# Causal attention scaled by a capacity-limited mixture-of-experts gate, plus residual

A Trainium2 kernel in raw Bass, and a series of changes to it. Each change is traced through the code, then its result is given.

The kernel walks 32 tiles of 128 tokens, in two sequences of 16, through causal attention, with 8 experts run after tile 27 and tiles 28 to 31 finished last. Each tile's scores come in chunks of up to 512 keys: the tensor engine makes scores and value products, the scalar engine takes exponentials and fp16 high halves, and the vector engine makes low halves and normalises the result. The probabilities of a chunk are turned into `pT` either by tensor-engine transposes (`turn`) or, where `by_dma` says so, by a DMA transpose from a `p_rows` buffer on the sync queue (`chunk_turn`). The sync queue also moves groups of `x` through the two `xg` buffers and loads expert weights, while the GpSimd engine fetches and combines expert rows. Every engine runs its own queue, and counted semaphores such as `pT_lo`, `pT_in`, `pv_full` and `x_in` order them.

## The inputs

The reference program's inputs, by name, type and shape:

~~~text
L0_attn_x: float32 [2, 2048, 256]
L0_attn_W_qk: float32 [256, 256]
L0_attn_W_v: float32 [256, 256]
L0_attn_alibi_slope: float32 [1]
L0_ffn_Wr: float32 [256, 8]
L0_ffn_W1: float32 [8, 256, 1024]
L0_ffn_W2: float32 [8, 1024, 256]
~~~

## The kernel

This version passes the check below. Parts that the changes do not touch are left out, as marked.

~~~python
from contextlib import ExitStack
import concourse.bass as bass
from concourse import mybir
P = 128
B, S, D = 2, 2048, 256
E, F = 8, 1024
T = B * S
CAP = T // E
KD = D // P
NT = S // P
TILES = B * NT
GT = 4
GTOK = GT * P
NG = NT // GT
GROUPS = B * NG
NF = F // P
SJ = CAP // P
ROW = D + 8
PCOL, TCOL = 0, 1
NOWHERE = float(1 << 20)
PIECE = 512
WCOLS = KD * F
PIECES = WCOLS // PIECE
X_UP = 2.0 ** 2
ACC_DOWN = 2.0 ** -8 / X_UP
W_TOP = 14
E_TOP = 4
UNDO = 2.0 ** 8
SM_SCALE = 2.0 ** -4
P_UP = 2.0 ** 14
VCOLS = D + 2
EPS = 1e-5
HALVED = 6
PICK, SPLIT, QRY, VAL = -2, -1, 0, KD
RANK = HALVED
UNITS = HALVED + 1
LATE = GROUPS - 1
REST = TILES - GT
HB = 4
NX = 3
LEAD = 2
SPLIT_AT = {1: (0, 1), 2: (2,), 3: (3,), 4: (4,), 5: (5,), 6: (6, 7)}
MAX_AT = {2: (0, 1), 3: (2, 3), 4: (4, 5), 5: (6, 7)}
# ... lines 44 to 47 left out
ALU = mybir.AluOpType
ACT = mybir.ActivationFunctionType
AX = mybir.AxisListType
def chunks(t):
    return t % NT // GT + 1 if 0 <= t < TILES else 0
def chunk_no(t, c):
    return sum(chunks(k) for k in range(t)) + c
def chunk_blocks(t, c):
    return GT if c < chunks(t) - 1 else t % GT + 1
def key_slot(b, g):
    return g if g else b * NG
def coming(t):
    return chunks(t + 1) if t + 1 != REST else 0
def left(t):
    return chunks(t - 1) if t != REST else 0
def layer_kernel(nc, x, w_qk, w_v, slope, w_r, w_e, out, slots, rows, tops, gates):
    with ExitStack() as ctx:
        def sb(name, shape, dt=F32):
            return ctx.enter_context(nc.sbuf_tensor(name, shape, dt))
        def sem(name):
            return ctx.enter_context(nc.semaphore(name))
# ... lines 69 to 94 left out
        xnr += [backs.rearrange("p j d -> p (j d)")[:, 0:GT * ROW].rearrange("p (j r) -> p j r", j=GT)]
        halves = [xnr[k][:, :, 0:D].bitcast(F16) for k in range(NX)]
        xn_h = [halves[k][:, :, 0:D] for k in range(NX)]
        xn_l = [halves[k][:, :, D:2 * D] for k in range(NX)]
# ... lines 99 to 107 left out
        rstd = [sb(f"rstd{k}", [P, GT]) for k in range(2)]
        xT = sb("xT", [P, NG + 1, GT, 2 * KD, P], F16)
        v_h = sb("v_h", [P, NG + 1, GT, VCOLS], F16)
        even = sb("even", [P, 4 * KD])
        v_l = sb("v_l", [P, NG + 1, GT, D], F16)
        qT_h = [sb(f"qT_h{k}", [P, KD, GTOK], F16) for k in range(2)]
        qT_l = [sb(f"qT_l{k}", [P, KD, GTOK], F16) for k in range(2)]
        logits = sb("logits", [P, 2, GT, E])
        lmax = sb("lmax", [P, GT])
# ... lines 117 to 120 left out
        kmax = sb("kmax", [P, GT])
        chosen = sb("chosen", [P, GT, E], F16)
        counts = sb("counts", [P, GT + 1, E])
        place = sb("place", [P, GT, E])
# ... lines 125 to 136 left out
        sc = sb("sc", [P, 2, S])
        cmin = sb("cmin", [P, 2, NG])
        rmin = sb("rmin", [P, 2])
        rinv = sb("rinv", [P, 2])
        pT = sb("pT", [P, 2, NT, 2, P], F16)
        wsmall = sc[:, 1, 0:3 * KD * D].rearrange("p (a k n) -> p a k n", a=3, k=KD)
        raw = sb("raw", [P, 2, WCOLS])
        wraw = [sc, raw]
        w_h = [sb(f"w_h{k}", [P, 2, WCOLS], F16) for k in range(2)]
        w_l = [sb(f"w_l{k}", [P, 2, WCOLS], F16) for k in range(2)]
        pmax = sb("pmax", [P, 2, PIECES])
        wmax = sb("wmax", [P, 2])
# ... lines 149 to 154 left out
        ymul = [sb(f"ymul{k}", [P, 1]) for k in range(2)]
        xeT = [sb(f"xeT{k}", [P, 2 * KD, CAP], F16) for k in range(2)]
        enote = [sb(f"enote{k}", [P, SJ, ROW - D]) for k in range(2)]
        pk = [sb(f"pk{k}", [P, SJ]) for k in range(2)]
        get_idx = [sb(f"get_idx{k}", [P, SJ], U32) for k in range(2)]
        put_idx = [sb(f"put_idx{k}", [P, SJ], U32) for k in range(2)]
        hid_h = sb("hid_h", [P, HB, CAP], F16)
        hid_l = sb("hid_l", [P, HB, CAP], F16)
        gate = sb("gate", [P, SJ, D])
        wall = gate.rearrange("p j d -> p (j d)")[:, 0:2 * P]
        back = [[backs[:, j, :] for j in range(SJ)],
                [xg[j // 2].rearrange("p g d -> p (g d)")[:, j % 2 * 2 * D:(j % 2 + 1) * 2 * D] for j in range(SJ)]]
        p_rows = [sb(f"p_rows{k}", [P, GT, 2, P], F16) for k in range(2)]
        warm = sb("warm", [P, 5])
        root = sb("root", [P, GT])
        seed = [sb(f"seed{k}", [P, GT]) for k in range(2)]
        seed_sq = sb("seed_sq", [P, GT])
        seed_sqv = sb("seed_sqv", [P, GT])
        bank = [ctx.enter_context(nc.psum_tensor(f"bank{k}", [P, 512], F32)) for k in range(8)]
        sc_ps, tr_ps, pv_ps, aux = bank[0:2], bank[2:4], bank[4:6], bank[6:8]
        small_turn, small_back = bank[1][0:3, 0:P], bank[6][:, 0:3]
        x_ps = pv_ps
        w_turn, w_back = aux[0][0:2, 0:P], aux[1][:, 0:2]
        y_ps = [[bank[2 + 2 * k + j // 2][:, j % 2 * D:(j % 2 + 1) * D] for j in range(SJ)] for k in range(2)]
        x_in = [sem(f"x_in{k}") for k in range(2)]
# ... lines 180 to 229 left out
        below_made = sem("below_made")
        lexp_made = sem("lexp_made")
        chosen_made = sem("chosen_made")
        prob_set = sem("prob_set")
        slot_made = sem("slot_made")
        score_full = sem("score_full")
        score_read = sem("score_read")
        least_made = sem("least_made")
        exp_made = sem("exp_made")
        turned = sem("turned")
        pT_hi = sem("pT_hi")
        pT_lo = sem("pT_lo")
        pT_in = [sem(f"pT_in{k}") for k in range(2)]
        pv_full = sem("pv_full")
        s_made = sem("s_made")
        w_maxed = sem("w_maxed")
        w_put = sem("w_put")
        w_spread = sem("w_spread")
        w_turned = sem("w_turned")
        w_repeated = sem("w_repeated")
        w_told = sem("w_told")
        w_scaled = sem("w_scaled")
        w_hi = sem("w_hi")
        w_lo = sem("w_lo")
        idx_made = sem("idx_made")
# ... lines 255 to 270 left out
        gates_e = gates.rearrange("(e j p) d -> e p j d", p=P, j=SJ)
        last_s, last_g, last_in = so[LATE % 2], so[1 - LATE % 2], xn
        slots_e = slots.rearrange("(e j p) d -> e p j d", p=P, j=SJ)
        slots_r = slots[:, 0:D].bitcast(F16).rearrange("(e r) d -> e r d", r=CAP)
        w_k = w_e.rearrange("e k p n -> e p k n")
        block = ctx.enter_context(nc.Block())
        def score_bank(t, n):
            return aux[n % 2] if t == REST else sc_ps[n % 2]
        def least(t):
            return cmin[:, t % 2, 0:1] if chunks(t) == 1 else rmin[:, t % 2:t % 2 + 1]
        def steps(t):
            return range(max(coming(t), chunks(t), left(t)))
        def last_step(t, c):
            return c == len(steps(t)) - 1
        def by_dma(t, c):
            if t in (REST - 1, TILES - 1):
                return False
            if chunks(t) == 4:
                return c == 1 if t == NT - 1 else c in ((1, 2) if t < NT else (0, 1, 2))
            return chunks(t) == 3 and c < 2
        def turn_no(t, c):
            return sum(not by_dma(k, m) for k in range(t) for m in range(chunks(k))) + sum(not by_dma(t, m) for m in range(c))
        def dma_no(t, c):
            return chunk_no(t, c) - turn_no(t, c)
        def chunk_cols(t, c):
            return slice(c * GTOK, c * GTOK + chunk_blocks(t, c) * P)
        def turned_halves(t, c):
            at = pT[:, t % 2, c * GT:c * GT + chunk_blocks(t, c), :, :]
            return at[:, :, 0, :], at[:, :, 1, :]
        def row_halves(t, c):
            k = dma_no(t, c) % 2
            return p_rows[k][:, :, 0, :], p_rows[k][:, :, 1, :]
        def in_blocks(ap):
            return ap.rearrange("p (b t) -> p b t", t=P)
        def units_after(t, c):
            g, j = t // GT + 1, t % GT
            first, last = c == 0, last_step(t, c)
            early = {0: [(1, QRY), (1, QRY + 1)], 1: [(1, VAL), (1, VAL + 1), (0, PICK)],
                     2: [(1, VAL + 2), (1, VAL + 3)], 3: [(0, RANK)] * first, 4: [(1, PICK)] * last,
                     5: [(1, RANK)] * last, 6: [(2, QRY), (2, QRY + 1)] * first + [(2, VAL), (2, VAL + 1)] * last,
                     7: [(2, VAL + 2), (2, VAL + 3)] * last, 8: [(2, PICK)] * first + [(2, RANK)] * (c == 1),
                     NT + GT: [(NG + 1, RANK)] * first}.get(t, [])
            if g >= LATE or t < 2 * GT:
                mine = []
            elif j == 0:
                mine = [QRY, QRY + 1] * last
            elif j < GT - 1:
                mine = [VAL + 2 * j - 2, VAL + 2 * j - 1] * last
            else:
                mine = [PICK] * first + [RANK] * (last and g != NG + 1)
            later = [(n, SPLIT) for n in SPLIT_TILE if (t, c) == (SPLIT_TILE[n], 1 if chunks(t) == GT else len(steps(t)) - 1)]
            end = {REST - 8: [SPLIT] * first,
                   REST - 5: [VAL, VAL + 1] * last,
                   REST - 4: [VAL + 2, VAL + 3] * first + [PICK] * (c == 1),
                   REST - 3: [RANK] * first,
                   REST - 2: [QRY, QRY + 1] * last}.get(t, [])
            return early + [(g, n) for n in mine] + later + [(LATE, n) for n in end]
        SPLIT_TILE = {2: 3, 3: 6, 4: 10, 5: 13, 6: 15}
        STATS_TILE = {4: 3, 8: 4, 11: 5, 13: 6, 14: 7}
        FIRST_MAX, FIRST_SCALE, FIRST_SPLIT = (9, 9, 9, 9, 10, 10, 10, 11), 12, (13, 13, 13, 14, 15, 20, 21, 22)
        SECOND_MAX = (25, 25, 26, 26, 26, 27, 27, 27)
        SECOND_LOAD = 23
        FIRST_ROWS = REST - 2
        in_order = [(0, n) for n in range(RANK)]
        in_order += [(g, n) for t in range(REST) for c in steps(t) for g, n in units_after(t, c) if n >= QRY]
        in_halves = [(g, n) for g, n in in_order if n < RANK]
        def unit_no(g, n):
            return in_order.index((g, n))
        def half_no(g, n):
            return in_halves.index((g, n))
        def part(n, t, c):
            tight = len(steps(t)) - (3 if coming(t) > chunks(t) else 2)
            free = [s for s in steps(t) if s != tight]
            calm = [s for s in free if PICK not in [m for _, m in units_after(t, s)]] or free
            return [k for k in range(n) if calm[k * len(calm) // n] == c]
        def ahead_of_low(t, c):
            return 0 < c == chunks(t) < coming(t)
        def share(tiles, t, c):
            at = [q for q in range(2 * PIECES) if tiles[q] == t]
            return [at[k] for k in part(len(at), t, c)]
        def piece(q):
            return q // PIECES, slice(q % PIECES * PIECE, (q % PIECES + 1) * PIECE)
        def var_to(g):
            return 1 if g == 0 else g + 2
        def tile_rows(g, h):
            return xT[:, g, 2 * h:2 * h + 2, 0:KD, :], xT[:, g, 2 * h:2 * h + 2, KD:2 * KD, :]
        def turned_tiles(h):
            return x_ps[h][:, :].rearrange("p (j k t) -> p j k t", j=2, k=KD)
        def made_to(g):
            return g * GT + GT if g < 2 else GT + GT + g - 1
        def rows_to(g):
            return g - 1
        def turned_to(g):
            return ((g - 2) // NX + 1) * GT * 16
        def apart(eng):
            eng.sem_inc(passed, 1)
        @block.sync
        def _(sp):
# ... lines 369 to 372 left out
            def spread(e):
                sp.wait_ge(w_maxed, e + 1)
                sp.dma_start(tops[e, 0:2 * P].rearrange("(p m) -> p m", m=2), wmax[:, :]).then_inc(w_put, 16)
                sp.wait_ge(w_put, e * 16 + 16)
                sp.dma_start(wall[:, :], tops[e, 0:2 * P].partition_broadcast(P)).then_inc(w_spread, 16)
            def turn(g):
                at = key_slot(g // NG, g % NG)
                if g > NG:
                    sp.wait_ge(score_full, chunk_no(NT, 0))
                for j in range(GT):
                    sp.wait_ge(xn_lo, rows_to(g))
                    sp.dma_start_transpose(xT[:, at, j, :, :], halves[g % NX][:, j, :]).then_inc(xT_in[g % NX], 16)
# ... lines 385 to 389 left out
            def group_out(g):
                k, n = g % 2, (g // 2 + 1) * 16
                sp.wait_ge(x_in[k], n)
                sp.dma_start(out_g[g], xg[k][:, :, :]).then_inc(out_first[k], 16)
                sp.dma_start(rows_g[g][:, :, 0:D], xg[k][:, :, :]).then_inc(rows_x[k], 16)
            def group_in(g):
                k, n = g % 2, (g // 2 + 1) * 16
                sp.wait_ge(xn_made, made_to(g))
                sp.wait_ge(out_first[k], n)
                sp.wait_ge(rows_x[k], n)
                sp.dma_start(xg[k][:, :, :], x_g[g + 2]).then_inc(x_in[k], 16)
            def group_s(g):
                sp.wait_ge(s_made, g * GT + GT)
                sp.dma_start(rows_g[g][:, :, D:2 * D], so[g % 2][:, :, :]).then_inc(rows_s[g % 2], 16)
            def next_rows(e):
                k = e % 2
                if e >= 2:
                    sp.wait_ge(h_full, (e - 1) * NF)
                    sp.wait_ge(idx_made, e - 1)
                sp.dma_start(enote[k][:, :, :], slots_e[e][:, :, D:ROW]).then_inc(enote_in[k], 16)
                sp.dma_start_transpose(xeT[k][:, :, :], slots_r[e]).then_inc(xeT_in[k], 16)
            def chunk_turn(t, c):
                i = dma_no(t, c)
                sp.wait_ge(pT_lo, chunk_no(t, c) + 1)
                sp.wait_ge(pv_full, t - 1)
                sp.dma_start_transpose(pT[:, t % 2, c * GT:c * GT + GT, :, :].rearrange("p b h t -> p (b h) t"),
                                       p_rows[i % 2][:, :, :, :].rearrange("p b h t -> p (b h t)")
                                       ).then_inc(pT_in[i % 2], 16)
            def next_weights(e):
                k = e % 2
                sp.wait_ge(w_lo, (e - 1) * 2 * PIECES)
                sp.dma_start(wraw[k][:, :, :], w_k[e]).then_inc(w_in[k], 16)
            sp.wait_ge(small_in, 48)
            group_out(0)
            group_in(0)
            rows_of(0)
            for t in range(REST):
                g = t // GT
                if t % GT == 0 and g + 1 < LATE and g + 1 != NG + 1:
                    group_out(g + 1)
                if t % GT == 1:
                    if g + 1 <= NG:
                        group_in(g + 1)
                    if g:
                        group_s(g - 1)
                if t == 1:
                    rows_of(1)
                if t == 5:
                    sp.dma_start(raw[:, :, :], w_k[0]).then_inc(w_in[1], 16)
                if t == SPLIT_TILE[NG + 1]:
                    group_out(NG + 1)
                for c in steps(t):
                    if by_dma(t, c):
                        chunk_turn(t, c)
                if t == SPLIT_TILE[NG + 1]:
                    group_in(NG + 1)
                for n in (*SPLIT_TILE, LATE):
                    if t == {5: 14, LATE: REST - 8}.get(n, SPLIT_TILE.get(n)):
                        turn(n)
                if t == FIRST_SCALE - 1:
                    spread(0)
                if t == SECOND_LOAD:
                    sp.wait_ge(w_lo, 2 * PIECES)
                    sp.dma_start(raw[:, :, :], w_k[1]).then_inc(w_in[1], 16)
                if t == FIRST_ROWS:
                    for k in range(NX):
                        sp.wait_ge(slots_out[k], len(range(k, GROUPS, NX)) * GT * 16)
                    next_rows(0)
                    next_rows(1)
            spread(1)
            sp.wait_ge(turned, turn_no(REST, 0))
            sp.wait_ge(pT_lo, chunk_no(REST, 0))
            sp.dma_start(sc[:, :, :], w_k[2]).then_inc(w_in[0], 16)
            group_s(LATE - 1)
            def gates_out(e):
                sp.wait_ge(gate_made, (e + 1) * SJ + 2 * SJ)
                sp.dma_start(gates_e[e], gate[:, :, :]).then_inc(gates_put, 16)
            for e in range(E):
# ... lines 468 to 471 left out
                if e == E - 2:
                    sp.wait_ge(xn_lo, rows_to(LATE))
                    sp.dma_start(last_in[:, :, :], x_g[LATE]).then_inc(last_x, 16)
                gates_out(e)
            for t in range(REST, TILES):
                for c in steps(t):
                    if by_dma(t, c):
                        chunk_turn(t, c)
            for j in range(GT):
                if j < 2:
                    sp.wait_ge(mixed_pool, j + 1)
                else:
                    sp.wait_ge(mixed_dve, j - 1)
                sp.dma_start(out_g[LATE][:, j, :], last_s[:, j, :]).then_inc(out_last, 16)
            sp.wait_ge(out_last, GT * 16)
        @block.gpsimd
# ... lines 488 to 490 left out
            def step(ins):
                count[0] += 1
                ins.then_inc(pool_step, 1)
            def settle():
                pool.wait_ge(pool_step, count[0])
# ... lines 496 to 532 left out
            def slope_bias(cols):
                return g_.tensor_scalar(bias[:, cols], bias[:, cols], bias_mul[:, 0:1], 1.0, ALU.mult, ALU.mult)
# ... lines 535 to 602 left out
            def fetch(e, k, j):
                g_.indirect_dma_start(
                    back[k][j][:, :], None, rows[:, :],
                    bass.IndirectOffsetOnAxis(ap=get_idx[k][:, j:j + 1], axis=0)).then_inc(back_in[j], 16)
# ... lines 607 to 622 left out
            def put_landed(e):
                for j in range(SJ):
                    pool.wait_ge(out_put[j], e * 16 + 16)
                pool.sem_inc(put_over, 1)
            def expert(e, k):
                for j in range(SJ):
                    b = back[k][j]
                    pool.wait_ge(gate_made, e * SJ + j + 1 + 2 * SJ)
                    pool.wait_ge(back_in[j], e * 16 + 16)
                    g_.tensor_tensor(b[:, D:2 * D], gate[:, j, :], b[:, D:2 * D], ALU.mult).then_inc(gated, 1)
                    pool.wait_ge(gated, e * SJ + j + 1)
                    g_.tensor_tensor(b[:, 0:D], b[:, D:2 * D], b[:, 0:D], ALU.add).then_inc(done_made, 1)
                for j in range(SJ):
                    put(e, k, j)
                put_landed(e)
                if e + 1 < E:
                    pool.wait_ge(idx_made, e + 2)
                    apart(pool)
                    for j in range(SJ):
                        fetch(e + 1, 1 - k, j)
# ... lines 643 to 662 left out
        def _(dve):
            v = nc.vector
            count = [0]
            def step(ins):
                count[0] += 1
                ins.then_inc(dve_step, 1)
                dve.wait_ge(dve_step, count[0])
# ... lines 670 to 699 left out
            def turned_low(g, h):
                dve.wait_ge(xT_hi, 2 * g + h + 1)
                hi, lo = tile_rows(g, h)
                v.scalar_tensor_tensor(lo, turned_tiles(h), X_UP, hi, ALU.mult, ALU.subtract).then_inc(xT_lo, 1)
# ... lines 704 to 714 left out
            def started(ins):
                count[0] += 1
                ins.then_inc(dve_step, 1)
                return count[0]
# ... lines 719 to 825 left out
            def finish(t):
                k, g = t % 2, t // GT
                dve.wait_ge(pv_full, t + 1)
                step(v.reciprocal(rinv[:, k:k + 1], pv_ps[k][:, D:D + 1]))
                if t >= REST + 2:
                    j = t - REST
                    v.scalar_tensor_tensor(last_s[:, j, :], pv_ps[k][:, 0:D], rinv[:, k:k + 1], last_g[:, j, :],
                                           ALU.mult, ALU.mult).then_inc(s_made, 1)
                    dve.wait_ge(s_made, t + 1)
                    dve.wait_ge(last_x, 16)
                    v.tensor_tensor(last_s[:, j, :], last_s[:, j, :], last_in[:, j, :], ALU.add).then_inc(mixed_dve, 1)
                    return
                if t % GT == 0 and g >= 2:
                    dve.wait_ge(rows_s[g % 2], g // 2 * 16)
                v.tensor_scalar(so[g % 2][:, t % GT, :], pv_ps[k][:, 0:D], rinv[:, k:k + 1], value_mul[:, 0:1],
                                ALU.mult, ALU.mult).then_inc(s_made, 1)
            def largest(buf, q):
                m, cols = piece(q)
                last = v.tensor_reduce(pmax[:, m, q % PIECES:q % PIECES + 1], buf[:, m, cols], AX.X, ALU.max,
                                       apply_absolute_value=True)
                if q == 2 * PIECES - 1:
                    step(last)
                    v.tensor_reduce(wmax[:, :], pmax[:, :, :], AX.X, ALU.max).then_inc(w_maxed, 1)
# ... lines 849 to 852 left out
            def scale(e, k):
                if e < 2:
                    dve.wait_ge(w_spread, e * 16 + 16)
                    step(v.tensor_reduce(wtop[:, :], wall[:, :].rearrange("p (q m) -> p m q", m=2), AX.X, ALU.max))
                    scales(wtop[:, :], wexp[:, :], wup[k][:, :], wdn[:, :], E_TOP)
                else:
                    dve.wait_ge(w_told, e - 1)
                    scales(w_back, wexp[:, :], wup[k][:, :], wdn[:, :], E_TOP)
                v.tensor_scalar(ymul[k][:, :], wdn[:, 0:1], wdn[:, 1:2], 1.0 / X_UP, ALU.mult, ALU.mult
                                ).then_inc(w_scaled, 1)
            def split_low(buf, e, k, q):
                m, cols = piece(q)
                dve.wait_ge(w_hi, e * 2 * PIECES + q + 1)
                v.scalar_tensor_tensor(w_l[k][:, m, cols], buf[:, m, cols], wup[k][:, m:m + 1], w_h[k][:, m, cols],
                                       ALU.mult, ALU.subtract).then_inc(w_lo, 1)
# ... lines 868 to 876 left out
            def hidden(m, f):
                dve.wait_ge(h_hi, m + 1)
                v.scalar_tensor_tensor(hid_l[:, f % HB, :], sc_ps[f % 2][:, :], 0.0, hid_h[:, f % HB, :],
                                       ALU.max, ALU.subtract).then_inc(h_lo, 1)
            query_weights()
# ... lines 882 to 914 left out
            def tile(t):
                for c in steps(t):
                    if c < coming(t) and not ahead_of_low(t, c):
                        score(t + 1, c)
                    if ahead_of_low(t, c + 1):
                        score(t + 1, c + 1)
                    for g, n in units_after(t, c):
                        if n == RANK:
                            unit(g, n)
                    if (t, c) == (SPLIT_TILE[2] + 1, 0):
                        split(2)
                    if c < chunks(t):
                        low(t, c)
                    if last_step(t, c) and left(t):
                        finish(t - 1)
                    for g, n in units_after(t, c):
                        if n != RANK and (g, n) != (2, SPLIT):
                            unit(g, n)
                    between(t, c)
            def between(t, c):
                if t in STATS_TILE:
                    norm_stats(STATS_TILE[t], part(GT, t, c))
                    if last_step(t, c):
                        norm_var(STATS_TILE[t])
                for q in share(FIRST_MAX, t, c):
                    dve.wait_ge(w_in[1], 16)
                    largest(raw, q)
                if (t, c) == (FIRST_SCALE, 2):
                    scale(0, 0)
                for q in share(FIRST_SPLIT, t, c):
                    split_low(raw, 0, 0, q)
                for q in share(SECOND_MAX, t, c):
                    dve.wait_ge(w_in[1], 32)
                    largest(raw, q)
            for t in range(REST):
                tile(t)
            hidden(0, 0)
            finish(REST - 1)
            hidden(1, 1)
            def expert(e):
                k, o, more, far = e % 2, 1 - e % 2, e + 1 < E, e + 2 < E
                for f in range(NF):
                    if more or f + LEAD < NF:
                        hidden(e * NF + f + LEAD, f + LEAD)
                    if not more and f < 2:
                        score(REST, 2 * f)
                        score(REST, 2 * f + 1)
                    if f == 2:
                        take_rows(e)
                    if more:
                        if f == 0 and e:
                            repeat_top(e + 1)
                        if f == min(SPLIT_AT):
                            scale(e + 1, o)
                        for q in SPLIT_AT.get(f, ()):
                            split_low(wraw[o], e + 1, o, q)
                    if far:
                        if f == min(MAX_AT):
                            dve.wait_ge(w_in[k], e // 2 * 16 + (48 if k else 16))
                        for q in MAX_AT.get(f, ()):
                            largest(wraw[k], q)
            for e in range(E):
                expert(e)
            for t in range(REST, TILES):
                tile(t)
                if t == REST + 2:
                    dve.wait_ge(last_gates, GT * 16)
                    step(v.tensor_scalar(last_g[:, 2:GT, :], last_g[:, 2:GT, :], value_mul[:, 0:1], None, ALU.mult))
            finish(TILES - 1)
        @block.scalar
        def _(act):
            a_ = nc.scalar
            act.dma_start(wsmall[:, 1], w_v.rearrange("(k p) n -> p k n", p=P)).then_inc(small_in, 16)
            act.dma_start(xg[0][:, :, :], x_g[0]).then_inc(x_in[0], 16)
            act.wait_ge(small_in, 48)
            act.dma_start(xg[1][:, :, :], x_g[1]).then_inc(x_in[1], 16)
            act.wait_ge(consts_made, 1)
            def split(g):
                k = g % NX
                if g >= NX:
                    act.wait_ge(slots_out[k], g // NX * GT * 16)
                    if g - NX >= 2:
                        act.wait_ge(xT_in[k], turned_to(g - NX))
                act.wait_ge(xn_made, made_to(g))
                a_.activation(xn_h[k][:, :, :], xn[:, :, :], ACT.Copy, scale=X_UP).then_inc(xn_hi, 1)
            def chance(g):
                act.wait_ge(below_made, g + 1)
                a_.activation(lexp[:, :, :], below[:, :, :], ACT.Exp).then_inc(lexp_made, 1)
            def unit(g, n):
# ... lines 1004 to 1008 left out
                u = unit_no(g, n)
                a, at = aux[u % 2], key_slot(g // NG, g % NG)
                act.wait_ge(aux_full, u + 1)
                if n < VAL:
                    a_.activation(qT_h[g % 2][:, n - QRY, :], a[:, :], ACT.Copy, scale=ACC_DOWN).then_inc(hi_made, 1)
                else:
                    if g >= 2 and n == VAL:
                        act.wait_ge(below_made, g - 1)
                    a_.activation(logits[:, g % 2, n - VAL, :], a[:, D:D + E], ACT.Copy, scale=logit_mul[:, 0:1]
                                  ).then_inc(logits_made, 1)
                    a_.activation(v_h[:, at, n - VAL, 0:D], a[:, 0:D], ACT.Copy, scale=ACC_DOWN).then_inc(hi_made, 1)
            def probs(t, cs):
                k = t % 2
                act.wait_ge(least_made, t + 1)
                for c in cs:
                    cols = slice(c * GTOK, c * GTOK + chunk_blocks(t, c) * P)
                    a_.activation(sc[:, k, cols], sc[:, k, cols], ACT.Exp, bias=least(t), scale=-1.0
                                  ).then_inc(exp_made, 1)
            def high(t, c):
                n, w = chunk_no(t, c), chunk_blocks(t, c) * P
                if by_dma(t, c):
                    i = dma_no(t, c)
                    act.wait_ge(exp_made, n + 1)
                    if i >= 2:
                        act.wait_ge(pT_in[i % 2], i // 2 * 16)
                    hi, _ = row_halves(t, c)
                    p = sc[:, t % 2, chunk_cols(t, c)]
                else:
                    act.wait_ge(turned, turn_no(t, c) + 1)
                    hi, _ = turned_halves(t, c)
                    p = tr_ps[n % 2][:, 0:w]
                a_.activation(hi, in_blocks(p), ACT.Copy, scale=P_UP).then_inc(pT_hi, 1)
            def split_high(buf, e, k, q):
                m, cols = piece(q)
                act.wait_ge(w_scaled, e + 1)
                a_.activation(w_h[k][:, m, cols], buf[:, m, cols], ACT.Copy, scale=wup[k][:, m:m + 1]
                              ).then_inc(w_hi, 1)
            def hidden(m, f):
                act.wait_ge(h_full, m + 1)
                a_.activation(hid_h[:, f % HB, :], sc_ps[f % 2][:, :], ACT.Relu).then_inc(h_hi, 1)
            def small_highs():
                a_.activation(wvr_h[:, :, D:D + E], wsmall[:, 2, :, 0:E], ACT.Copy, scale=small_up[:, 2:3]
                              ).then_inc(small_hi, 1)
                for k in range(KD):
                    act.wait_ge(wv_turned, k + 1)
                    a_.activation(wvr_h[:, k, 0:D], tr_ps[k][:, 0:D], ACT.Copy, scale=small_up[:, 1:2]
                                  ).then_inc(small_hi, 1)
            def turned_high(g, h):
                act.wait_ge(x_turned, 2 * g + h + 1)
                hi, _ = tile_rows(g, h)
                a_.activation(hi, turned_tiles(h), ACT.Copy, scale=X_UP).then_inc(xT_hi, 1)
            def roots(g):
                act.wait_ge(var_made, var_to(g))
                a_.activation(root[:, :], var[g][:, :], ACT.Sqrt).then_inc(root_made, 1)
            def mean(j):
                act.wait_ge(x_in[1], 16)
                a_.activation(so[0][:, j, :], xg[1][:, j, :], ACT.Copy, scale=1.0 / D, accum_out=mv[1][:, j, 0:1]
                              ).then_inc(mean_made, 1)
            def square(j):
                act.wait_ge(mean_made, j - 1)
                a_.activation(so[1][:, j, :], xg[1][:, j, :], ACT.Square, bias=mv[1][:, j, 0:1], scale=-1.0,
                              accum_out=mv[1][:, j, 1:2]).then_inc(square_made, 1)
# ... lines 1071 to 1073 left out
            square(2)
            act.wait_ge(small_scaled, 1)
            a_.activation(wqk_h[:, :, :], wsmall[:, 0], ACT.Copy, scale=small_up[:, 0:1]).then_inc(small_hi, 1)
            mean(3)
            turned_high(0, 0)
            turned_high(0, 1)
            square(3)
            act.dma_start(slots.rearrange("(k p) r -> p k r", p=P),
                          empty[:, :].unsqueeze(1).to_broadcast([P, T // P, ROW])).then_inc(slots_empty, 16)
            small_highs()
# ... lines 1084 to 1094 left out
            def tile(t):
                for c in steps(t):
                    if c < chunks(t):
                        high(t, c)
                    if (t, c) == (REST, 1):
                        a_.activation(warm[:, 3:4], empty[:, 0:1], ACT.Exp)
                    ahead = min(coming(t), 2) if last_step(t, c) and (c or t % GT != 1) else 0
                    if ahead:
                        probs(t + 1, range(ahead))
                    for g, n in units_after(t, c):
                        if n != PICK:
                            unit(g, n)
                    for q in share(FIRST_SPLIT, t, c):
                        split_high(raw, 0, 0, q)
                    if last_step(t, c) and ahead < coming(t):
                        probs(t + 1, range(ahead, coming(t)))
                    for g, n in units_after(t, c):
                        if n == PICK:
                            chance(g)
            for t in range(REST):
                tile(t)
            act.wait_ge(consts_made, 1)
            a_.activation(warm[:, 0:1], empty[:, 0:1], ACT.Silu)
            for f in range(LEAD):
                hidden(f, f)
            def expert(e):
                k, o, more = e % 2, 1 - e % 2, e + 1 < E
                for f in range(NF):
                    if more or f + LEAD < NF:
                        hidden(e * NF + f + LEAD, f + LEAD)
                    if not more and f == 1:
                        a_.activation(warm[:, 1:2], empty[:, 0:1], ACT.Exp)
                    if not more and f in (2, 3):
                        probs(REST, range(2 * f - 4, 2 * f - 2))
                    if not more and f == 4:
                        a_.activation(warm[:, 2:3], empty[:, 0:1], ACT.Silu)
                    if more:
                        for q in SPLIT_AT.get(f, ()):
                            split_high(wraw[o], e + 1, o, q)
                act.wait_ge(idx_made, e + 1)
                if e:
                    act.wait_ge(gates_put, e * 16)
                for j in range(SJ):
                    act.wait_ge(y_full, e * (SJ // 2) + j // 2 + 1)
                    act.wait_ge(done_made, e * SJ + SJ)
                    a_.activation(gate[:, j, :], y_ps[k][j], ACT.Silu, scale=pk[k][:, j:j + 1]).then_inc(gate_made, 1)
            for e in range(E):
                expert(e)
            for t in range(REST, TILES):
                tile(t)
        @block.tensor
        def _(pe):
# ... lines 1147 to 1150 left out
            def unit(g, n):
                if n < QRY:
                    return
                u = unit_no(g, n)
                a, at = aux[u % 2], key_slot(g // NG, g % NG)
                if u >= 2:
                    pe.wait_ge(aux_read, u - 1)
                if n == (VAL if g == LATE else QRY):
                    if g < 2:
                        pe.wait_ge(xT_lo, 2 * g + 2 if g else 1)
# ... lines 1161 to 1164 left out
                if n < VAL:
                    cols = slice((n - QRY) * P, (n - QRY + 1) * P)
                    for j in [slice(0, 2), slice(2, GT)] if g == 0 else [slice(0, GT)]:
                        if g == 0 and j.start:
                            pe.wait_ge(xT_lo, 2)
                        for d in range(KD):
# ... lines 1171 to 1191 left out
            def score(t, c):
                n, m, w, g = chunk_no(t, c), chunk_blocks(t, c), chunk_blocks(t, c) * P, t // GT
                at = key_slot(t // NT, c)
                if c == 0 and t % GT == 0:
                    pe.wait_ge(aux_read, unit_no(g, VAL - 1) + 1)
                if n >= 2:
# ... lines 1198 to 1203 left out
            def turn(t, c):
                n = chunk_no(t, c)
                pe.wait_ge(exp_made, n + 1)
                if n >= 2:
                    pe.wait_ge(pT_lo, n - 1)
                for q in range(chunk_blocks(t, c)):
                    col = c * GTOK + q * P
                    last = pe.transpose(tr_ps[n % 2][:, q * P:(q + 1) * P], sc[:, t % 2, col:col + P], ident[:, :])
                last.then_inc(turned, 1)
            def values(t, c):
                n, at = chunk_no(t, c), key_slot(t // NT, c)
                if by_dma(t, c):
                    i = dma_no(t, c)
                    pe.wait_ge(pT_in[i % 2], i // 2 * 16 + 16)
                else:
                    pe.wait_ge(pT_lo, n + 1)
                if c == chunks(t) - 1:
                    pe.wait_ge(aux_read, unit_no(t // GT, VAL + t % GT) + 1)
                if c == 0 and t >= 2:
                    pe.wait_ge(s_made, t - 1)
                for q in range(chunk_blocks(t, c)):
                    kb = c * GT + q
                    p_h, p_l = pT[:, t % 2, kb, 0, :], pT[:, t % 2, kb, 1, :]
                    pe.matmul(pv_ps[t % 2][:, 0:D + 1], p_h, v_h[:, at, q, 0:D + 1],
                              start=kb == 0, stop=False)
                    pe.matmul(pv_ps[t % 2][:, 0:D], p_h, v_l[:, at, q, :], start=False, stop=False)
                    last = pe.matmul(pv_ps[t % 2][:, 0:D + 1], p_l, v_h[:, at, q, 0:D + 1],
                                     start=False, stop=kb == t % NT)
                if c == chunks(t) - 1:
                    last.then_inc(pv_full, 1)
            def up(e, f, k, first=False):
# ... lines 1235 to 1244 left out
            def down(e, f, k, tiles=range(SJ)):
# ... lines 1246 to 1250 left out
                for j in tiles:
                    rows_ = slice(j * P, (j + 1) * P)
                    last = product(y_ps[k][j], hid_h[:, f % HB, rows_], hid_l[:, f % HB, rows_],
                                   w_h[k][:, 1, cols], w_l[k][:, 1, cols], f == 0 and j % 2 == 0, f == NF - 1, True)
                    if f == NF - 1 and j % 2:
                        last.then_inc(y_full, 1)
            def warm_up(n):
# ... lines 1258 to 1294 left out
            def tile(t):
                for c in steps(t):
                    if c < coming(t):
                        score(t + 1, c)
                    if c < left(t):
                        values(t - 1, c)
                    if c < chunks(t) and not by_dma(t, c):
                        turn(t, c)
                    for g, n in units_after(t, c):
                        unit(g, n)
# ... lines 1305 to 1312 left out
            def expert(e):
                k, o, more = e % 2, 1 - e % 2, e + 1 < E
                for f in range(NF):
                    if f + LEAD < NF:
                        up(e, f + LEAD, k)
                    elif more:
                        up(e + 1, f + LEAD - NF, o)
                    if not more and f < 2:
                        if f == 0:
                            pe.wait_ge(w_scaled, E)
                        score(REST, 2 * f)
                        score(REST, 2 * f + 1)
                    if more or f < NF - LEAD:
                        down(e, f, k)
                    if more and e and f == 1:
                        pe.wait_ge(w_repeated, e)
                        pe.wait_ge(w_scaled, e + 1)
                        pe.transpose(w_back, wrep[:, :], ident[0:2, 0:2]).then_inc(w_told, 1)
                    if e + 2 < E and f == NF - 1:
                        pe.wait_ge(w_maxed, e + 3)
                        if e:
                            pe.wait_ge(w_repeated, e)
                        pe.transpose(w_turn, wmax[:, :], ident[:, :]).then_inc(w_turned, 1)
                if not more:
                    for j in range(0, SJ, 2):
                        for f in range(NF - LEAD, NF):
                            down(e, f, k, range(j, j + 2))
# ... lines 1340 to 1348 left out
def kernel(**inputs):
# ... lines 1350 to 1352 left out
    def plain(name):
        return np.ascontiguousarray(np.asarray(inputs[name]))
# ... lines 1355 to 1362 left out
    args = [nc.dram_tensor(n, a.shape, mybir.dt.from_np(a.dtype), kind="ExternalInput").ap()
            for n, a in arrays.items()]
    args.append(nc.dram_tensor("out_0", (T, D), F32, kind="ExternalOutput").ap())
    args.append(nc.dram_tensor("slots", (T, ROW), F32).ap())
    args.append(nc.dram_tensor("rows", (REST * P, 2 * D), F32).ap())
    args.append(nc.dram_tensor("tops", (E + 1, 3 * P), F32).ap())
    args.append(nc.dram_tensor("gates", (T, D), F32).ap())
# ... lines 1370 to 1373 left out
~~~

## The check

Each version is built for the chip and then run in the instruction-level simulator with its race detector on. The run must end, and the outputs must be finite and agree with the reference within bounds. A version can fail by a data race (a PSUM bank conflict among them), a semaphore race, a deadlock, NaN or inf, wrong values, a read of memory that it has not written, or a refusal by the build. The simulator fills memory that was never written with NaN and refuses most reads of bytes that still belong to an earlier tile.

## Change 1, to the kernel above

This one passes the check and is taken as given; some later changes start from it.

~~~diff
--- before.py
+++ after.py
@@ -239,7 +239,7 @@
         turned = sem("turned")
         pT_hi = sem("pT_hi")
         pT_lo = sem("pT_lo")
-        pT_in = [sem(f"pT_in{k}") for k in range(2)]
+        pT_in = [sem(f"pT_in{k}") for k in range(NX)]
         pv_full = sem("pv_full")
         s_made = sem("s_made")
         w_maxed = sem("w_maxed")
@@ -283,11 +283,9 @@
         def last_step(t, c):
             return c == len(steps(t)) - 1
         def by_dma(t, c):
-            if t in (REST - 1, TILES - 1):
+            if t == REST - 1:
                 return False
-            if chunks(t) == 4:
-                return c == 1 if t == NT - 1 else c in ((1, 2) if t < NT else (0, 1, 2))
-            return chunks(t) == 3 and c < 2
+            return c in {3: (1,), 4: (1, 2)}.get(chunks(t), ())
         def turn_no(t, c):
             return sum(not by_dma(k, m) for k in range(t) for m in range(chunks(k))) + sum(not by_dma(t, m) for m in range(c))
         def dma_no(t, c):
@@ -438,11 +436,10 @@
                     sp.dma_start(raw[:, :, :], w_k[0]).then_inc(w_in[1], 16)
                 if t == SPLIT_TILE[NG + 1]:
                     group_out(NG + 1)
+                    group_in(NG + 1)
                 for c in steps(t):
                     if by_dma(t, c):
                         chunk_turn(t, c)
-                if t == SPLIT_TILE[NG + 1]:
-                    group_in(NG + 1)
                 for n in (*SPLIT_TILE, LATE):
                     if t == {5: 14, LATE: REST - 8}.get(n, SPLIT_TILE.get(n)):
                         turn(n)
@@ -939,7 +936,7 @@
                 for q in share(FIRST_MAX, t, c):
                     dve.wait_ge(w_in[1], 16)
                     largest(raw, q)
-                if (t, c) == (FIRST_SCALE, 2):
+                if (t, c) == (FIRST_SCALE, 1):
                     scale(0, 0)
                 for q in share(FIRST_SPLIT, t, c):
                     split_low(raw, 0, 0, q)
@@ -977,7 +974,7 @@
                 expert(e)
             for t in range(REST, TILES):
                 tile(t)
-                if t == REST + 2:
+                if t == REST + 1:
                     dve.wait_ge(last_gates, GT * 16)
                     step(v.tensor_scalar(last_g[:, 2:GT, :], last_g[:, 2:GT, :], value_mul[:, 0:1], None, ALU.mult))
             finish(TILES - 1)
~~~

## Change 2, to the kernel above

~~~diff
--- before.py
+++ after.py
@@ -164,7 +164,8 @@
         wall = gate.rearrange("p j d -> p (j d)")[:, 0:2 * P]
         back = [[backs[:, j, :] for j in range(SJ)],
                 [xg[j // 2].rearrange("p g d -> p (g d)")[:, j % 2 * 2 * D:(j % 2 + 1) * 2 * D] for j in range(SJ)]]
-        p_rows = [sb(f"p_rows{k}", [P, GT, 2, P], F16) for k in range(2)]
+        p_rows = [sb(f"p_rows{k}", [P, GT, 2, P], F16) for k in range(NX - 1)]
+        p_rows += [hid_h[:, HB - 2:HB, :].rearrange("p f t -> p (f t)").rearrange("p (b h t) -> p b h t", b=GT, h=2)]
         warm = sb("warm", [P, 5])
         root = sb("root", [P, GT])
         seed = [sb(f"seed{k}", [P, GT]) for k in range(2)]
@@ -239,7 +240,7 @@
         turned = sem("turned")
         pT_hi = sem("pT_hi")
         pT_lo = sem("pT_lo")
-        pT_in = [sem(f"pT_in{k}") for k in range(2)]
+        pT_in = [sem(f"pT_in{k}") for k in range(NX)]
         pv_full = sem("pv_full")
         s_made = sem("s_made")
         w_maxed = sem("w_maxed")
@@ -283,11 +284,11 @@
         def last_step(t, c):
             return c == len(steps(t)) - 1
         def by_dma(t, c):
-            if t in (REST - 1, TILES - 1):
+            if chunk_blocks(t, c) < GT:
                 return False
-            if chunks(t) == 4:
-                return c == 1 if t == NT - 1 else c in ((1, 2) if t < NT else (0, 1, 2))
-            return chunks(t) == 3 and c < 2
+            if t < NT:
+                return c == 1 if t == NT - 1 else c in {3: (0, 1), 4: (1, 2)}.get(chunks(t), ())
+            return c in {REST - 1: (0,), TILES - 1: (0, 1)}.get(t, steps(t) if t >= NT + GT else ())
         def turn_no(t, c):
             return sum(not by_dma(k, m) for k in range(t) for m in range(chunks(k))) + sum(not by_dma(t, m) for m in range(c))
         def dma_no(t, c):
@@ -298,7 +299,7 @@
             at = pT[:, t % 2, c * GT:c * GT + chunk_blocks(t, c), :, :]
             return at[:, :, 0, :], at[:, :, 1, :]
         def row_halves(t, c):
-            k = dma_no(t, c) % 2
+            k = dma_no(t, c) % NX
             return p_rows[k][:, :, 0, :], p_rows[k][:, :, 1, :]
         def in_blocks(ap):
             return ap.rearrange("p (b t) -> p b t", t=P)
@@ -326,6 +327,7 @@
                    REST - 2: [QRY, QRY + 1] * last}.get(t, [])
             return early + [(g, n) for n in mine] + later + [(LATE, n) for n in end]
         SPLIT_TILE = {2: 3, 3: 6, 4: 10, 5: 13, 6: 15}
+        TURN_TILE = {2: 3, 3: 6, 4: 11, 5: 15, 6: 15, LATE: REST - 8}
         STATS_TILE = {4: 3, 8: 4, 11: 5, 13: 6, 14: 7}
         FIRST_MAX, FIRST_SCALE, FIRST_SPLIT = (9, 9, 9, 9, 10, 10, 10, 11), 12, (13, 13, 13, 14, 15, 20, 21, 22)
         SECOND_MAX = (25, 25, 26, 26, 26, 27, 27, 27)
@@ -413,8 +415,8 @@
                 sp.wait_ge(pT_lo, chunk_no(t, c) + 1)
                 sp.wait_ge(pv_full, t - 1)
                 sp.dma_start_transpose(pT[:, t % 2, c * GT:c * GT + GT, :, :].rearrange("p b h t -> p (b h) t"),
-                                       p_rows[i % 2][:, :, :, :].rearrange("p b h t -> p (b h t)")
-                                       ).then_inc(pT_in[i % 2], 16)
+                                       p_rows[i % NX][:, :, :, :].rearrange("p b h t -> p (b h t)")
+                                       ).then_inc(pT_in[i % NX], 16)
             def next_weights(e):
                 k = e % 2
                 sp.wait_ge(w_lo, (e - 1) * 2 * PIECES)
@@ -443,8 +445,8 @@
                         chunk_turn(t, c)
                 if t == SPLIT_TILE[NG + 1]:
                     group_in(NG + 1)
-                for n in (*SPLIT_TILE, LATE):
-                    if t == {5: 14, LATE: REST - 8}.get(n, SPLIT_TILE.get(n)):
+                for n in TURN_TILE:
+                    if t == TURN_TILE[n]:
                         turn(n)
                 if t == FIRST_SCALE - 1:
                     spread(0)
@@ -1029,8 +1031,8 @@
                 if by_dma(t, c):
                     i = dma_no(t, c)
                     act.wait_ge(exp_made, n + 1)
-                    if i >= 2:
-                        act.wait_ge(pT_in[i % 2], i // 2 * 16)
+                    if i >= NX:
+                        act.wait_ge(pT_in[i % NX], i // NX * 16)
                     hi, _ = row_halves(t, c)
                     p = sc[:, t % 2, chunk_cols(t, c)]
                 else:
@@ -1214,7 +1216,7 @@
                 n, at = chunk_no(t, c), key_slot(t // NT, c)
                 if by_dma(t, c):
                     i = dma_no(t, c)
-                    pe.wait_ge(pT_in[i % 2], i // 2 * 16 + 16)
+                    pe.wait_ge(pT_in[i % NX], i // NX * 16 + 16)
                 else:
                     pe.wait_ge(pT_lo, n + 1)
                 if c == chunks(t) - 1:
~~~

It rotates the row buffers and `pT_in` over three, placing the third of `p_rows` inside `hid_h`, widens `by_dma`, and schedules the group transposes from `TURN_TILE`. Two things are to be checked: whether `hid_h` slots 2 and 3 are free whenever `p_rows[2]` is in use, and whether each step of `steps(t)` that `by_dma` accepts is a chunk that `high` and `low` fill.

`p_rows[2]` covers `hid_h` slots 2 and 3, 2048 bytes per partition. Around the experts it holds number 26, chunk (27, 0), and then number 29, chunk (28, 2). Before `high(28, 2)` the scalar queue has waited `y_full` at 16, past the last `down` reading those slots. Before the experts, the release of chunk (27, 0) is known only through the count of `pT_in[2]`, so this place rests on the next.

From tile 20 on, `by_dma` accepts four-block steps of `steps(t)`. `coming(23)` is 3, so `steps(23)` is `range(3)`, and `chunk_blocks(23, 2)` is 23 % 4 + 1 = 4. Tile 23 has two chunks, yet `chunk_turn(23, 2)` is issued. `dma_no(23, 2)` and `dma_no(24, 0)` are both 20, so both calls add 16 to `pT_in[2]`, which numbers 2 to 17 left at 96.

`values(24, 0)` waits 20 // 3 * 16 + 16 = 112. The extra call, filling `pT[:, 1, 8:12]`, already brings that. The tensor engine can then read `pT[:, 0, 0:4]` before its own transpose has landed.

Verdict: it fails with a semaphore race.

Result: the version failed with a semaphore race.

~~~text
SemaphoreRace: PE (I-5375) waits for semaphore $183 pT_in2 >= 112, which can be met by SP (I-239) (incremented it to 112) and also by SP (I-244) (incremented it to 128): on hardware the wait may pass after either.
~~~

## Change 3, on top of change 1

~~~diff
--- before.py
+++ after.py
@@ -239,7 +239,7 @@
         turned = sem("turned")
         pT_hi = sem("pT_hi")
         pT_lo = sem("pT_lo")
-        pT_in = [sem(f"pT_in{k}") for k in range(NX)]
+        pT_in = [sem(f"pT_in{k}") for k in range(2)]
         pv_full = sem("pv_full")
         s_made = sem("s_made")
         w_maxed = sem("w_maxed")
@@ -440,6 +440,8 @@
                 for c in steps(t):
                     if by_dma(t, c):
                         chunk_turn(t, c)
+                if t == SPLIT_TILE[NG + 1]:
+                    group_in(NG + 1)
                 for n in (*SPLIT_TILE, LATE):
                     if t == {5: 14, LATE: REST - 8}.get(n, SPLIT_TILE.get(n)):
                         turn(n)
~~~

It declares two `pT_in` semaphores in place of three, and adds a call of `group_in(NG + 1)` after the `chunk_turn` loop while the one before the loop stays. Two things are to be checked: whether the two `pT_in` semaphores serve every index used, and whether every write that `group_in` makes to `xg[1]` has landed before the readers released by `x_in[1]` start.

`chunk_turn`, `high` and `values` all index `pT_in` with `i % 2`, so 0 and 1 are the only indices and two semaphores serve them.

`group_in(5)` has k = 1 and n = 48. It waits `xn_made` at 12 and `out_first[1]` and `rows_x[1]` at 48, then loads `x_g[7]` into all of `xg[1]` and adds 16 to `x_in[1]`. The loads of groups 1, 3 and 5 brought that semaphore to 48; the first call makes 64. Between the two calls stand `chunk_turn(13, 1)` and `chunk_turn(13, 2)`, which wait only `pT_lo` and `pv_full`. The second call's three waits are already met, and nothing on the sync queue between the two loads waits `x_in[1]` at 64.

So a second load writes `xg[1]` while the first may still be writing it. The Trainium skill's DMA page says a later descriptor may finish its write before an earlier one on the same ring. The source bytes agree, but the count is spoiled as well: 64 of the final 80 can be reached by completions drawn from both loads, with some partitions still holding group 5.

Verdict: it fails with a data race.

Result: the version failed with a data race.

~~~text
RaceCondition: Single-core race (core 0)
WRITE(xg1) without proper synchronization with prior op WRITE(xg1) that updates x_in1 to 64, but this WRITE only waited on x_in1 >= 48. Both are SDMA packets (numbered per (queue, engine) ring, over the whole run, in the order their producers registered them): prior is packets on HWDGE queue of SP (qSPDynamicHW) engines 0,1,2,3,4,5,6,7,8,9,10,11,12,13,14,15 (#52 on engine 0); current is packets on HWDGE queue of SP (qSPDynamicHW) engines 0,1,2,3,4,5,6,7,8,9,10,11,12,13,14,15 (#55 on engine 0): same ring (engine 0), but no packet from #52 up to (not including) #55 carries DMB or WB, and a bit o [cut]
[cut]
~~~

## Change 4, to the kernel above

This one passes the check and is taken as given; a later change starts from it.

~~~diff
--- before.py
+++ after.py
@@ -164,7 +164,8 @@
         wall = gate.rearrange("p j d -> p (j d)")[:, 0:2 * P]
         back = [[backs[:, j, :] for j in range(SJ)],
                 [xg[j // 2].rearrange("p g d -> p (g d)")[:, j % 2 * 2 * D:(j % 2 + 1) * 2 * D] for j in range(SJ)]]
-        p_rows = [sb(f"p_rows{k}", [P, GT, 2, P], F16) for k in range(2)]
+        p_rows = [sb(f"p_rows{k}", [P, GT, 2, P], F16) for k in range(NX - 1)]
+        p_rows += [hid_h[:, HB - 2:HB, :].rearrange("p f t -> p (f t)").rearrange("p (b h t) -> p b h t", b=GT, h=2)]
         warm = sb("warm", [P, 5])
         root = sb("root", [P, GT])
         seed = [sb(f"seed{k}", [P, GT]) for k in range(2)]
@@ -239,7 +240,7 @@
         turned = sem("turned")
         pT_hi = sem("pT_hi")
         pT_lo = sem("pT_lo")
-        pT_in = [sem(f"pT_in{k}") for k in range(2)]
+        pT_in = [[sem(f"pT_in{k}_{c}") for c in range(NG)] for k in range(2)]
         pv_full = sem("pv_full")
         s_made = sem("s_made")
         w_maxed = sem("w_maxed")
@@ -283,22 +284,25 @@
         def last_step(t, c):
             return c == len(steps(t)) - 1
         def by_dma(t, c):
-            if t in (REST - 1, TILES - 1):
+            if chunk_blocks(t, c) < GT:
                 return False
-            if chunks(t) == 4:
-                return c == 1 if t == NT - 1 else c in ((1, 2) if t < NT else (0, 1, 2))
-            return chunks(t) == 3 and c < 2
+            if t < NT:
+                return c == 1 if t == NT - 1 else c in {3: (0, 1), 4: (1, 2)}.get(chunks(t), ())
+            return c in {REST - 1: (0,), TILES - 1: (0, 1)}.get(t, steps(t) if t >= NT + GT else ())
         def turn_no(t, c):
             return sum(not by_dma(k, m) for k in range(t) for m in range(chunks(k))) + sum(not by_dma(t, m) for m in range(c))
         def dma_no(t, c):
             return chunk_no(t, c) - turn_no(t, c)
+        in_rows = [(t, c) for t in range(TILES) for c in range(chunks(t)) if by_dma(t, c)]
+        def landed(t, c):
+            return sum(by_dma(k, c) for k in range(t % 2, t + 1, 2)) * 16
         def chunk_cols(t, c):
             return slice(c * GTOK, c * GTOK + chunk_blocks(t, c) * P)
         def turned_halves(t, c):
             at = pT[:, t % 2, c * GT:c * GT + chunk_blocks(t, c), :, :]
             return at[:, :, 0, :], at[:, :, 1, :]
         def row_halves(t, c):
-            k = dma_no(t, c) % 2
+            k = dma_no(t, c) % NX
             return p_rows[k][:, :, 0, :], p_rows[k][:, :, 1, :]
         def in_blocks(ap):
             return ap.rearrange("p (b t) -> p b t", t=P)
@@ -326,6 +330,7 @@
                    REST - 2: [QRY, QRY + 1] * last}.get(t, [])
             return early + [(g, n) for n in mine] + later + [(LATE, n) for n in end]
         SPLIT_TILE = {2: 3, 3: 6, 4: 10, 5: 13, 6: 15}
+        TURN_TILE = {2: 3, 3: 6, 4: 11, 5: 15, 6: 15, LATE: REST - 8}
         STATS_TILE = {4: 3, 8: 4, 11: 5, 13: 6, 14: 7}
         FIRST_MAX, FIRST_SCALE, FIRST_SPLIT = (9, 9, 9, 9, 10, 10, 10, 11), 12, (13, 13, 13, 14, 15, 20, 21, 22)
         SECOND_MAX = (25, 25, 26, 26, 26, 27, 27, 27)
@@ -409,12 +414,12 @@
                 sp.dma_start(enote[k][:, :, :], slots_e[e][:, :, D:ROW]).then_inc(enote_in[k], 16)
                 sp.dma_start_transpose(xeT[k][:, :, :], slots_r[e]).then_inc(xeT_in[k], 16)
             def chunk_turn(t, c):
-                i = dma_no(t, c)
+                k = dma_no(t, c) % NX
                 sp.wait_ge(pT_lo, chunk_no(t, c) + 1)
                 sp.wait_ge(pv_full, t - 1)
                 sp.dma_start_transpose(pT[:, t % 2, c * GT:c * GT + GT, :, :].rearrange("p b h t -> p (b h) t"),
-                                       p_rows[i % 2][:, :, :, :].rearrange("p b h t -> p (b h t)")
-                                       ).then_inc(pT_in[i % 2], 16)
+                                       p_rows[k][:, :, :, :].rearrange("p b h t -> p (b h t)")
+                                       ).then_inc(pT_in[t % 2][c], 16)
             def next_weights(e):
                 k = e % 2
                 sp.wait_ge(w_lo, (e - 1) * 2 * PIECES)
@@ -443,8 +448,8 @@
                         chunk_turn(t, c)
                 if t == SPLIT_TILE[NG + 1]:
                     group_in(NG + 1)
-                for n in (*SPLIT_TILE, LATE):
-                    if t == {5: 14, LATE: REST - 8}.get(n, SPLIT_TILE.get(n)):
+                for n in TURN_TILE:
+                    if t == TURN_TILE[n]:
                         turn(n)
                 if t == FIRST_SCALE - 1:
                     spread(0)
@@ -1027,10 +1032,10 @@
             def high(t, c):
                 n, w = chunk_no(t, c), chunk_blocks(t, c) * P
                 if by_dma(t, c):
-                    i = dma_no(t, c)
                     act.wait_ge(exp_made, n + 1)
-                    if i >= 2:
-                        act.wait_ge(pT_in[i % 2], i // 2 * 16)
+                    if dma_no(t, c) >= NX:
+                        b, m = in_rows[dma_no(t, c) - NX]
+                        act.wait_ge(pT_in[b % 2][m], landed(b, m))
                     hi, _ = row_halves(t, c)
                     p = sc[:, t % 2, chunk_cols(t, c)]
                 else:
@@ -1213,8 +1218,7 @@
             def values(t, c):
                 n, at = chunk_no(t, c), key_slot(t // NT, c)
                 if by_dma(t, c):
-                    i = dma_no(t, c)
-                    pe.wait_ge(pT_in[i % 2], i // 2 * 16 + 16)
+                    pe.wait_ge(pT_in[t % 2][c], landed(t, c))
                 else:
                     pe.wait_ge(pT_lo, n + 1)
                 if c == chunks(t) - 1:
~~~

## Change 5, on top of change 4

~~~diff
--- before.py
+++ after.py
@@ -288,7 +288,7 @@
                 return False
             if t < NT:
                 return c == 1 if t == NT - 1 else c in {3: (0, 1), 4: (1, 2)}.get(chunks(t), ())
-            return c in {REST - 1: (0,), TILES - 1: (0, 1)}.get(t, steps(t) if t >= NT + GT else ())
+            return c in {REST - 1: (0,), TILES - 1: (0, 1)}.get(t, range(chunks(t)) if t >= NT + GT else ())
         def turn_no(t, c):
             return sum(not by_dma(k, m) for k in range(t) for m in range(chunks(k))) + sum(not by_dma(t, m) for m in range(c))
         def dma_no(t, c):
~~~

It makes `by_dma` use `range(chunks(t))` instead of `steps(t)` for tiles from `NT + GT` on, apart from the two listed tiles. Two things are to be checked: whether `landed(t, c)` equals the increments that `chunk_turn` has put on `pT_in[t % 2][c]` through tile `t`, and whether `p_rows[2]` and the `hid_h` slots it shares are never in use together.

`steps(23)` is `range(3)` while `chunks(23)` is 2; no other tile that reaches this default has the two ranges differ. `by_dma(23, 2)` is now false, so every accepted pair is a real chunk. The sync queue calls `chunk_turn(t, c)` once per accepted pair, adding 16 to `pT_in[t % 2][c]`, and `landed` sums the same `by_dma` over tiles of that parity through t. For `pT_in[1][2]` these are tiles 13 and 29, and `landed(29, 2)` is 32. The sums agree.

Around the experts `p_rows[2]` holds number 26, chunk (27, 0), then number 29, chunk (28, 2). Slot 2 is first written by `hidden(2, 2)`, which waits `h_full` at 3, from `up(0, 2)` in `expert(0)`. `expert` calls no `values`, and `finish(REST - 1)` precedes the `hidden(1, 1)` whose lows `down(0, 1)` reads. So `values(27, 0)`, waiting `pT_in[1][0]` at 96, comes before `expert(0)`, and matmuls complete in order. Afterwards the last gates wait `y_full` at 16, past `down(7, 7)`, ahead of `high(28, 2)` on the scalar queue. The uses never overlap.

Verdict: it passes the check.

Result: the version passed the check.

## Change 6, on top of change 1

~~~diff
--- before.py
+++ after.py
@@ -239,7 +239,7 @@
         turned = sem("turned")
         pT_hi = sem("pT_hi")
         pT_lo = sem("pT_lo")
-        pT_in = [sem(f"pT_in{k}") for k in range(NX)]
+        pT_in = [sem(f"pT_in{k}") for k in range(2)]
         pv_full = sem("pv_full")
         s_made = sem("s_made")
         w_maxed = sem("w_maxed")
@@ -936,7 +936,7 @@
                 for q in share(FIRST_MAX, t, c):
                     dve.wait_ge(w_in[1], 16)
                     largest(raw, q)
-                if (t, c) == (FIRST_SCALE, 1):
+                if (t, c) == (FIRST_SCALE, 2):
                     scale(0, 0)
                 for q in share(FIRST_SPLIT, t, c):
                     split_low(raw, 0, 0, q)
~~~

It declares two `pT_in` semaphores in place of three and moves `scale(0, 0)` from step 1 to step 2 of tile `FIRST_SCALE`. Two things are to be checked: whether every `pT_in` index in `chunk_turn`, `high` and `values` stays below two, and whether tile `FIRST_SCALE` has a step 2 on the vector engine that comes before the first `split_low` of `raw`.

`chunk_turn` reads `p_rows[i % 2]` and increments `pT_in[i % 2]`; `high` waits `pT_in[i % 2]` at `i // 2 * 16`, and `values` waits the same semaphore at 16 more. i is `dma_no(t, c)`, which runs from 0 to 22 over the chunks that `by_dma` accepts. The remainder is 0 or 1 for each, so the two declared semaphores are all that is ever indexed.

`coming(12)` and `chunks(12)` are both 4, so `steps(12)` is `range(4)`, and the vector engine's `tile` calls `between(t, c)` at every step. `scale(0, 0)` therefore runs once, at step 2 of tile 12. `FIRST_SPLIT` begins with 13, so every `split_low` of `raw` stands in a later tile of the same queue. It also waits `w_hi`, whose `split_high` waits `w_scaled` at 1, the increment that ends `scale`. The wait inside `scale` is `w_spread` at 16. `spread(0)` supplies it from the sync queue's tile 11, after `w_maxed` from piece 7, which `FIRST_MAX` puts in tile 11. The chain runs forward only.

Verdict: it passes the check.

Result: the version passed the check.
